# A change to a kernel

A Trainium2 kernel in raw Bass. Each change is traced through the code before it is run; then its result is given, and at the end why.

## The inputs

From the reference program:

~~~python
kernel_name = 'mk_adaln_d2_jaxref_r4_1f09a2'
~~~

The reference program's inputs, by name, type and shape:

~~~text
L0_attn_x: float32 [8, 512, 256]
L0_attn_W_ret: float32 [256, 256]
L0_attn_b_ret: float32 [256]
L0_attn_ln1_scale: float32 [256]
L0_attn_ln1_bias: float32 [256]
L0_attn_W1: float32 [256, 1024]
L0_attn_b1: float32 [1024]
L0_attn_W2: float32 [1024, 256]
L0_attn_b2: float32 [256]
L0_attn_ln2_scale: float32 [256]
L0_attn_ln2_bias: float32 [256]
L0_ffn_gate_w: float32 [256, 8]
L0_ffn_w1: float32 [8, 256, 128]
L0_ffn_b1: float32 [8, 128]
L0_ffn_w2: float32 [8, 128, 256]
L0_ffn_b2: float32 [8, 256]
L0_c: float32 [8, 256]
L0_wmod: float32 [256, 1536]
L1_attn_q_w: float32 [256, 256]
L1_attn_q_b: float32 [256]
L1_attn_k_w: float32 [256, 256]
L1_attn_k_b: float32 [256]
L1_attn_v_w: float32 [256, 256]
L1_attn_v_b: float32 [256]
L1_attn_o_w: float32 [256, 256]
L1_attn_o_b: float32 [256]
L1_attn_qn_scale: float32 [256]
L1_attn_kn_scale: float32 [256]
L1_ffn_sg_w: float32 [512, 256]
L1_ffn_su_w: float32 [512, 256]
L1_ffn_sd_w: float32 [256, 512]
L1_ffn_router_w: float32 [8, 256]
L1_ffn_routing_bias: float32 [8]
L1_ffn_wg: float32 [8, 512, 256]
L1_ffn_wu: float32 [8, 512, 256]
L1_ffn_wd: float32 [8, 256, 512]
L1_c: float32 [8, 256]
L1_wmod: float32 [256, 1536]
~~~

## The kernel

This version passes the check below. Parts that the changes do not touch are left out, as marked.

~~~python
from contextlib import ExitStack
import concourse.bass as bass
from concourse import mybir
F32 = mybir.dt.float32
F32R = mybir.dt.float32r
BF16 = mybir.dt.bfloat16
I32 = mybir.dt.int32
ALU = mybir.AluOpType
ACT = mybir.ActivationFunctionType
AX = mybir.AxisListType.X
P = 128
B, S, D = 8, 512, 256
NT = S // P
KC = D // P
# ... lines 15 to 37 left out
        last = pe.matmul(out, left(i), right(j), start=n == 0, stop=n == len(steps) - 1)
    return last
def is_first(b):
    return isinstance(b, int) and b == 0
class Core:
# ... lines 43 to 65 left out
    def sem(self, name):
        sem = self.nc.alloc_semaphore(name)
# ... lines 68 to 221 left out
def retention_part(c, a, front):
    nc = c.nc
    with ExitStack() as ctx:
# ... lines 225 to 272 left out
        next_done, nextT_done = c.sem("next_done"), c.sem("nextT_done")
# ... lines 274 to 283 left out
        with nc.Block() as block:
# ... lines 285 to 310 left out
            def _(pool):
# ... lines 312 to 330 left out
                def gate_tables(b, after):
                    pool.wait_ge(n1_done, after)
                    pool.wait_ge(c.start, 1)
                    if not is_first(b):
# ... lines 335 to 366 left out
            def _(pe):
# ... lines 368 to 388 left out
                def widen(b, ms):
                    for m in ms:
                        if m == 0:
                            pe.wait_ge(h1_split, b + 1)
                        if m >= 2 or not is_first(b):
# ... lines 394 to 416 left out
                def next_by_feature(b):
                    pe.wait_ge(next_done, b + 1)
# ... lines 419 to 468 left out
            def _(act):
                def modulate_x(b, to, *ks):
                    for k in ks:
# ... lines 472 to 487 left out
                def gelu(b, ms):
                    for m in ms:
                        act.wait_ge(in_done, MC * b + m + 1)
                        if not (is_first(b) and m < G_BUFS):
# ... lines 492 to 496 left out
                def tail(b):
                    act.wait_ge(c.start, 1)
                    act.wait_ge(nextT_done, b + 1)
                    if not is_first(b):
# ... lines 501 to 545 left out
            def _(dve):
# ... lines 547 to 612 left out
                def normalise_next(b, x_made):
                    dve.wait_ge(xT_done, x_made)
                    norm_next.apply(dve, b, xn_x, x_tile(b), next_done)
# ... lines 616 to 728 left out
def gelu_experts_part(c, front, load_next_weights, next_weights):
    nc = c.nc
    with ExitStack() as ctx:
# ... lines 732 to 751 left out
        (tables_set, head_done, h_split, coef_done, coefT_done, coefT_kept, bias_done, acc_set, up_done,
         g_done, hidden_split, down_done, acc_done, y_done, x_done, xn_done, xT_done, next_done, squares_done, kept, rms_done) = (
            c.sem("e0_" + n) for n in
            ("tables_set head_done h_split coef_done coefT_done coefT_kept bias_done acc_set up_done "
             "g_done hidden_split down_done acc_done y_done x_done xn_done xT_done next_done squares_done kept rms_done").split())
        with nc.Block() as block:
# ... lines 758 to 761 left out
            def _(pool):
                def take_coef(b):
                    if not is_first(b):
# ... lines 765 to 787 left out
            def _(pe):
                def up(b, e):
                    if e == 0:
                        pe.wait_ge(h_split, b + 1)
                    for n, (lo, _) in enumerate(CHUNKS):
                        if is_first(b) and e == lo:
                            pe.wait_ge(up_split, n + 1)
                    if e >= 2 or not is_first(b):
# ... lines 796 to 799 left out
                def down(b, e):
                    for n, (lo, _) in enumerate(CHUNKS):
                        if is_first(b) and e == lo:
                            pe.wait_ge(down_split, n + 1)
                    pe.wait_ge(hidden_split, E * b + e + 1)
                    if e >= 2 or not is_first(b):
# ... lines 806 to 825 left out
                def sum_squares(b):
                    pe.wait_ge(next_done, b + 1)
# ... lines 828 to 872 left out
            def _(act):
                def head_of_h(b):
                    if not is_first(b):
# ... lines 876 to 878 left out
                def keep_coefT(b):
                    act.wait_ge(coefT_done, b + 1)
                    if not is_first(b):
                        act.wait_ge(bias_done, b)
                    nc.scalar.activation(coefT[:], tp_ps[0:E, 0, :], ACT.Identity).then_inc(coefT_kept, 1)
                def gelu(b, e):
                    act.wait_ge(up_done, E * b + e + 1)
                    if e >= 2 or not is_first(b):
# ... lines 887 to 896 left out
                def modulate(b, k):
                    act.wait_ge(c.start, 1)
                    act.wait_ge(xT_done, b + 1)
                    shift, scale = c.mod[:, 1, SA, k, bass.ds(b, 1)], c.mod[:, 1, CA, k, bass.ds(b, 1)]
                    nc.scalar.activation(c.hT[:, k, b, :], tp_ps[:, k, :], ACT.Identity, bias=shift, scale=scale)
                    last = nc.scalar.activation(squares[:, k, :], tp_ps[:, k, :], ACT.Square, bias=shift, scale=scale)
                    if k == KC - 1:
                        last.then_inc(next_done, 1)
# ... lines 905 to 915 left out
                def iteration(b, first=False, final=False):
                    for e in range(E):
# ... lines 918 to 928 left out
                        if e in (5, 6) and not first:
                            modulate(b - 1, e - 5)
# ... lines 931 to 1052 left out
        self.earlier, self.every = cut(P, ("q",)), cut(P, ("q",))
# ... lines 1054 to 1164 left out
def attention_part(c, tables, ds, w_qk, w_v, w_o):
# ... lines 1166 to 1171 left out
    with ExitStack() as ctx:
# ... lines 1173 to 1198 left out
        (tables_set, strips_set, head_done, h_split, qk_done, v_done, qk_scaled, v_kept,
         cos_done, rot_done, sin_done, qT_done, kT_done, q_head_done, k_head_done, qT_kept, kT_kept, v_placed, score_done, sig_done,
         av_done, raw_kept, turned_done, denom_done, inv_done, heads_done, oT_done, o_head_done, o_split, proj_done, gated,
         x_biased, x_done, xn_done, xT_done, next_done, logits_done, logits_kept, gb_done) = (
            c.sem("at_" + n) for n in
            ("tables_set strips_set head_done h_split qk_done v_done qk_scaled v_kept "
             "cos_done rot_done sin_done qT_done kT_done q_head_done k_head_done qT_kept kT_kept v_placed score_done sig_done "
             "av_done raw_kept turned_done denom_done inv_done heads_done oT_done o_head_done o_split proj_done gated "
             "x_biased x_done xn_done xT_done next_done logits_done logits_kept gb_done").split())
# ... lines 1208 to 1210 left out
        def bank(b, t):
            return sc_ps[:, t - 2, :] if is_first(b) and t >= 2 else a_ps[:, t % 2, :]
        ranks = a_ps[:, 0, 2 * NT * E:3 * NT * E]
        def strips_bank(b, t, which):
            if is_first(b):
# ... lines 1216 to 1238 left out
        with nc.Block() as block:
# ... lines 1240 to 1252 left out
            def _(pool):
# ... lines 1254 to 1260 left out
                def times_cos(b, t):
                    if t >= 2 or not is_first(b):
# ... lines 1263 to 1280 left out
                def iteration(b, par, past, coming, early=False):
                    if coming:
                        place_values(b + 1, 1 - par, early)
                    if coming:
# ... lines 1285 to 1288 left out
                    if coming:
# ... lines 1290 to 1294 left out
                    if past:
                        norm.invert(pool, b - 1)
                    scatter(b, 3, 8)
                    scatter(b, 4, 10)
                    if coming:
                        times_cos(b + 1, 2)
                    scatter(b, 5, 11)
                    if coming:
                        times_cos(b + 1, 3)
                    scatter(b, 6, 13)
                    scatter(b, 7, 15)
                pool.memset(eps[:], LN_EPS)
                pool.memset(ones[:], 1.0)
                pool.memset(v_ones[:], 1.0).then_inc(tables_set, 1)
                pool.wait_ge(tables_set, 1)
                norm_last.invert(pool, 0)
                pool.memset(sign[:], 1.0)
                pool.memset(odd[:], 1.0).then_inc(strips_set, 1)
                pool.wait_ge(strips_set, 1)
                for m in range(QUAD):
                    pool.memset(sign[MW * m:MW * m + HD, :], -1.0)
                    last = pool.memset(odd[MW * m:MW * m + HD, :], 0.0)
                last.then_inc(strips_set, 1)
                pool.wait_ge(strips_set, 2)
                pool.wait_ge(tables_loaded, N_TABLES)
                place_values(0, 0, early=True)
                for t in range(NT):
                    times_cos(0, t)
                pool.wait_ge(last_kept, 1)
                nc.gpsimd.tensor_tensor(c.inv_rms[:, B - 1], c.mean_square[:, B - 1], c.neg_half[:, 0:NT], ALU.pow
                                        ).then_inc(last_kept, 1)
                iteration(0, 0, False, True, early=True)
                ds.set_tables(pool)
                for b in range(1, B):
                    iteration(b, b % 2, True, b < B - 1)
                bias_x(B - 1)
                norm.invert(pool, B - 1)
            @block.tensor
            def _(pe):
                def values(b, *ts):
                    for t in ts:
                        if t == 0:
                            pe.wait_ge(h_split, b + 1)
                            if b >= 3:
                                pe.wait_ge(logits_kept, b - 2)
                            if b >= 4:
                                pe.wait_ge(ds.placed, b - 3)
                        if t == 2 and b >= 4:
                            pe.wait_ge(ds.rows_kept, 2 * (b - 4) + 1)
                        last = product(nc.tensor, rows_of(a_ps, t),
                                       [(lambda i, k=k: h_parts[:, i, k, t * P:(t + 1) * P], lambda j, k=k: w_v[:, j, k, :])
                                        for k in range(KC)])
                    last.then_inc(v_done, 1)
                def queries_keys(b, t):
                    if t < 2:
                        pe.wait_ge(v_kept, 2 * b + t + 1)
                    if t == 1 and b >= 4:
                        pe.wait_ge(ds.rows_kept, 2 * (b - 3))
                    if t >= 2 and not is_first(b):
                        pe.wait_ge((qT_kept, kT_kept)[t - 2], NT * b + 2)
                    product(nc.tensor, bank(b, t),
                            [(lambda i, k=k: h_parts[:, i, k, t * P:(t + 1) * P], lambda j, k=k: w_qk[:, j, k, :])
                             for k in range(KC)]).then_inc(qk_done, 1)
                def by_feature(b, t, which):
                    kept = (qT_kept, kT_kept)[which]
                    pe.wait_ge(rot_done, NT * b + t + 1)
                    if is_first(b):
                        if which and t >= 2:
                            pe.wait_ge(kept, t - 1)
                    elif t % 2:
                        pe.wait_ge(kept, NT * b + t)
                    elif which:
                        pe.wait_ge(qk_scaled, NT * b + t + 2)
                    for quad in range(QUADS):
                        at = (which * QUADS + quad) * P
                        n = in_bank(b, quad)
                        last = nc.tensor.transpose(strips_bank(b, t, which)[:, n * P:(n + 1) * P],
                                                   twice(b, t)[:, at:at + P], c.ident[:])
                    last.then_inc((qT_done, kT_done)[which], 1)
                def scores(b, par, u):
# ... lines 1375 to 1381 stand in the diff
                    for part in (HEAD, REST):
                        for m in range(QUAD):
                            strip = slice(MW * m, MW * (m + 1))
                            last = nc.tensor.matmul(sc_ps[:, m, :], kT[strip, 2 * pair + quad % 2, k * P:(k + 1) * P],
                                                    qT[strip, part, 2 * pair + quad % 2, :], start=part == HEAD, stop=part == REST)
                    last.then_inc(score_done, 1)
                def attend(b, par, u):
                    quad, k = u // NT, u % NT
                    if u == 0:
                        pe.wait_ge(v_placed, b + 1)
                    if k == 0 and (quad >= 2 or not is_first(b)):
                        pe.wait_ge(heads_done, QUADS * b + quad - 1)
                    pe.wait_ge(sig_done, UNITS * b + u + 1)
                    for m in range(QUAD):
                        at = (QUAD * quad + m) * VW
                        last = nc.tensor.matmul(o_ps[MW * m:MW * (m + 1), quad % 2, :], v_ones[:, par, k, at:at + MW],
                                                wide[:, u % 2, m * S:(m + 1) * S], start=k == 0, stop=k == NT - 1)
                    last.then_inc(av_done, 1)
                def quad_by_token(b, quad):
                    pe.wait_ge(raw_kept, QUADS * b + quad + 1)
                    for t in range(NT):
                        last = nc.tensor.transpose(o_ps[:, quad % 2, t * P:(t + 1) * P],
                                                   o_raw[:, t * P:(t + 1) * P], c.ident[:])
                    last.then_inc(turned_done, 1)
                def output_by_feature(b, coming):
                    pe.wait_ge(heads_done, QUADS * (b + 1))
                    if coming:
                        pe.wait_ge(qk_scaled, NT * (b + 2) + 2)
                    transposes(nc.tensor, c, a_ps, rows_by_token(b)).then_inc(oT_done, 1)
                def project(b, *ts):
                    for t in ts:
                        if t == 0:
                            pe.wait_ge(o_split, b + 1)
                        last = product(nc.tensor, rows_of(a_ps, t),
                                       [(lambda i, k=k: o_parts[:, i, k, t * P:(t + 1) * P],
                                         lambda j, k=k: w_o[:, j, k, :]) for k in range(KC)])
                    if t == NT - 1:
                        last.then_inc(proj_done, 1)
                def next_by_feature(b, coming):
                    if coming:
                        pe.wait_ge(qT_kept, NT * (b + 3))
                        pe.wait_ge(kT_kept, NT * (b + 3))
                    pe.wait_ge(xn_done, b + 1)
                    transposes(nc.tensor, c, a_ps, rows_by_token(b)).then_inc(xT_done, 1)
                def route(b):
                    pe.wait_ge(next_done, b + 1)
                    for t in range(NT):
                        for k in range(KC):
                            last = nc.tensor.matmul(a_ps[:, 0, t * E:(t + 1) * E], c.hT[:, k, b, t * P:(t + 1) * P],
                                                    router_w[:, k, :], start=k == 0, stop=k == KC - 1)
                    last.then_inc(logits_done, 1)
                def iteration(b, par, past, coming):
                    for u in range(UNITS):
                        if u + 1 < UNITS:
                            scores(b, par, u + 1)
                        elif coming:
                            scores(b + 1, 1 - par, 0)
                        if u == 0 and b >= 2:
                            pe.wait_ge(next_done, b - 1)
                            if b >= 3:
                                ds.rank(pe, b - 3, ranks)
                            route(b - 2)
                            if b >= 3:
                                ds.make_rows(pe, b - 3, 0, a_ps[:, 1, :])
                        attend(b, par, u)
                        if u % NT == 1 and u > NT:
                            quad_by_token(b, u // NT - 1)
                        if past:
                            if u == 1:
                                quad_by_token(b - 1, QUADS - 1)
                            elif u == 4:
                                output_by_feature(b - 1, coming)
                            elif u == 6:
                                project(b - 1, 0, 1)
                            elif u == 7:
                                project(b - 1, 2, 3)
                            elif u == 14:
                                next_by_feature(b - 1, coming)
                        if b >= 3 and u == 2:
                            if coming:
# ... lines 1462 to 1464 left out
                        if not coming and u == 15:
                            pe.wait_ge(next_done, b)
                            ds.rank(pe, b - 2, ranks)
                            route(b - 1)
                            ds.make_rows(pe, b - 2, 0, a_ps[:, 1, :])
                        if coming:
                            if u == 0:
                                values(b + 1, 0, 1)
                            elif u == 1:
                                values(b + 1, 2, 3)
                            elif u in (2, 3):
                                queries_keys(b + 1, u - 2)
                            elif u in (8, 9):
                                if past and u == 8:
                                    pe.wait_ge(gated, b)
                                by_feature(b + 1, u - 8, 0)
                                by_feature(b + 1, u - 8, 1)
                            elif u in (10, 11):
                                queries_keys(b + 1, u - 8)
                            elif u in (12, 13):
                                by_feature(b + 1, u - 10, 0)
                                by_feature(b + 1, u - 10, 1)
                values(0, 0, 1)
                values(0, 2, 3)
                pe.wait_ge(last_rows_done, 1)
                transposes(nc.tensor, c, o_ps, xn_last).then_inc(last_turned, 1)
                for t in range(NT):
                    queries_keys(0, t)
                by_feature(0, 0, 0)
                by_feature(0, 0, 1)
                by_feature(0, 1, 0)
                by_feature(0, 1, 1)
                pe.wait_ge(last_h_done, 1)
                pe.wait_ge(tables_set, 1)
                for t in range(NT):
                    for k in range(KC):
                        last = nc.tensor.matmul(o_ps[:, 0, t:t + 1], last_squares[:, k, t * P:(t + 1) * P], ones[:],
                                                start=k == 0, stop=k == KC - 1)
                last.then_inc(last_squares_done, 1)
                by_feature(0, 2, 0)
                by_feature(0, 2, 1)
                by_feature(0, 3, 0)
                by_feature(0, 3, 1)
                scores(0, 0, 0)
                pe.wait_ge(tables_loaded, N_TABLES)
                pe.wait_ge(last_kept, 1)
                for b in range(B):
                    iteration(b, b % 2, b > 0, b < B - 1)
                ds.make_rows(pe, B - 3, 1, sc_ps[:, 0, :])
                quad_by_token(B - 1, QUADS - 1)
                ds.make_rows(pe, B - 2, 0, sc_ps[:, 1, :])
                ds.make_rows(pe, B - 2, 1, sc_ps[:, 2, :])
                pe.wait_ge(logits_kept, B - 1)
                pe.wait_ge(ds.placed, B - 2)
                pe.wait_ge(ds.rows_kept, 2 * (B - 3) + 1)
                output_by_feature(B - 1, False)
                project(B - 1, 0, 1, 2, 3)
                ds.rank(pe, B - 2, sc_ps[:, 3, 0:NT * E])
                next_by_feature(B - 1, False)
                route(B - 1)
            @block.scalar
            def _(act):
                def head_of_h(b):
                    if not is_first(b):
                        act.wait_ge(c.start, 1)
                        act.wait_ge(qk_done, NT * b)
                    nc.scalar.activation(h_parts[:, HEAD], c.hT[:, :, b, :], ACT.Copy).then_inc(head_done, 1)
                def sigmoids(b, u):
                    if u >= 2 or not is_first(b):
                        act.wait_ge(av_done, UNITS * b + u - 1)
                    act.wait_ge(score_done, UNITS * b + u + 1)
                    nc.scalar.activation(wide[:, u % 2, :], sc_ps[:].rearrange("p n s -> p (n s)"),
                                         ACT.Sigmoid, scale=float(HD) ** -0.5).then_inc(sig_done, 1)
                def heads_by_feature(b, t):
                    cols = slice(t * P, (t + 1) * P)
                    act.wait_ge(qT_done, NT * b + t + 1)
                    nc.scalar.activation(in_pairs(qT[:, HEAD])[:, pairs(b), :, cols], by_pairs(strips_bank(b, t, 0)), ACT.Identity,
                                         scale=sign[:, 0:1]).then_inc(q_head_done, 1)
                    act.wait_ge(kT_done, NT * b + t + 1)
                    nc.scalar.activation(in_pairs(kT[:])[:, pairs(b), :, cols], by_pairs(strips_bank(b, t, 1)), ACT.Copy
                                         ).then_inc(k_head_done, 1)
# ... lines 1546 to 1559 stand in the diff
                        if past and u == 5:
                            output_head(b - 1)
# ... lines 1562 to 1568 stand in the diff
                            ds.keep_rows(act, b - 3, u // 2, a_ps[:, 1, :])
                        if b >= 2 and u == 2:
                            act.wait_ge(logits_kept, b - 1)
                            ds.probabilities(act, b - 2)
                def modulate_last():
                    act.wait_ge(last_turned, 1)
                    for k in range(KC):
                        shift, scale = c.mod[:, 1, SA, k, B - 1:B], c.mod[:, 1, CA, k, B - 1:B]
                        nc.scalar.activation(c.hT[:, k, B - 1, :], o_ps[:, k, :], ACT.Identity, bias=shift, scale=scale)
                        last = nc.scalar.activation(last_squares[:, k, :], o_ps[:, k, :], ACT.Square, bias=shift, scale=scale)
                    last.then_inc(last_h_done, 1)
                head_of_h(0)
                nc.scalar.activation(spare[:], c.neg_half[:, 0:1], ACT.Sigmoid)
                modulate_last()
                act.wait_ge(strips_set, 2)
                for t in range(NT):
                    heads_by_feature(0, t)
                head_of_h(1)
                for b in range(B):
                    iteration(b, b % 2, b > 0, b < B - 1, h_after=b < B - 2)
                ds.keep_rows(act, B - 3, 0, a_ps[:, 1, :])
                ds.keep_rows(act, B - 3, 1, sc_ps[:, 0, :])
                output_head(B - 1)
                act.wait_ge(logits_kept, B - 1)
                ds.probabilities(act, B - 2)
                ds.keep_rows(act, B - 2, 0, sc_ps[:, 1, :])
                ds.keep_rows(act, B - 2, 1, sc_ps[:, 2, :])
                modulate(B - 1)
                act.wait_ge(logits_kept, B)
                ds.probabilities(act, B - 1)
            @block.vector
            def _(dve):
                def rest_of_h(b):
                    dve.wait_ge(head_done, b + 1)
                    nc.vector.tensor_tensor(h_parts[:, REST], c.hT[:, :, b, :], h_parts[:, HEAD].bitcast(F32),
                                            ALU.subtract).then_inc(h_split, 1)
                def rotate(b, t):
                    dve.wait_ge(c.start, 1)
                    dve.wait_ge(qk_done, NT * b + t + 1)
                    buf = t % 2
                    nc.vector.scalar_tensor_tensor(out=qk[:, buf, :], in0=bank(b, t),
                                                   scalar=c.inv_rms[:, b, t:t + 1], in1=qk_bias[:], op0=ALU.mult,
                                                   op1=ALU.add).then_inc(qk_scaled, 1)
                    dve.wait_ge(qk_scaled, NT * b + t + 1)
                    src = qk[:, buf, :].rearrange("p (h d two) -> p h d two", two=2, d=HD // 2)
                    to = turned[:, buf, :].rearrange("p (h d two) -> p h d two", two=2, d=HD // 2)
                    sines = sin[:, t, :].rearrange("p (d two) -> p d two", two=2)
                    for i in range(2):
                        last = nc.vector.tensor_tensor(to[:, :, :, i], src[:, :, :, 1 - i],
                                                       sines[:, :, i].unsqueeze(1).broadcast_to([P, 2 * H, HD // 2]),
                                                       ALU.mult)
                    last.then_inc(sin_done, 1)
                def add_turned(b, t):
                    buf = t % 2
                    dve.wait_ge(sin_done, NT * b + t + 1)
                    dve.wait_ge(cos_done, NT * b + t + 1)
                    if t % 2:
                        dve.wait_ge(v_placed, b + 1)
                    if t >= 2:
                        dve.wait_ge(kT_done, NT * b + t - 1)
                    cosines, sines = (heads_of(v[:, buf, :]).unsqueeze(2).broadcast_to([P, 2 * H, 2, HD])
                                      for v in (rotated, turned))
                    nc.vector.tensor_tensor(twice(b, t).rearrange("p (h u d) -> p h u d", u=2, d=HD), cosines, sines,
                                            ALU.add).then_inc(rot_done, 1)
                def keep_by_feature(b, t):
                    cols = slice(t * P, (t + 1) * P)
                    dve.wait_ge(q_head_done, NT * b + t + 1)
                    for quads, slots in stretches(b):
                        last = nc.vector.scalar_tensor_tensor(out=qT[:, REST, slots, cols],
                                                              in0=by_quads(strips_bank(b, t, 0))[:, quads],
                                                              scalar=sign[:, 0:1], in1=qT[:, HEAD, slots, cols].bitcast(F32),
                                                              op0=ALU.mult, op1=ALU.subtract)
                    last.then_inc(qT_kept, 1)
                    dve.wait_ge(k_head_done, NT * b + t + 1)
                    for quads, slots in stretches(b):
                        last = nc.vector.scalar_tensor_tensor(out=kT[:, slots, cols],
                                                              in0=by_quads(strips_bank(b, t, 1))[:, quads],
                                                              scalar=odd[:, 0:1], in1=kT[:, slots, cols].bitcast(F32),
                                                              op0=ALU.mult, op1=ALU.subtract)
                    last.then_inc(kT_kept, 1)
                def keep_values(b, half):
                    dve.wait_ge(v_done, 2 * b + half + 1)
                    nc.vector.tensor_tensor(rows_by_token(b)[:, 2 * half:2 * half + 2, :], a_ps[:, half, :].rearrange("p (t d) -> p t d", t=2),
                                            v_bias[:].unsqueeze(1).broadcast_to([P, 2, D]), ALU.add).then_inc(v_kept, 1)
                def keep_quad(b, quad):
                    dve.wait_ge(av_done, UNITS * b + NT * (quad + 1))
                    nc.vector.tensor_copy(o_raw[:], o_ps[:, quad % 2, :]).then_inc(raw_kept, 1)
                def divide_quad(b, quad):
                    dve.wait_ge(turned_done, QUADS * b + quad + 1)
                    buf = quad % 2
                    got = o_ps[:, buf, :].rearrange("p (n w) -> p n w", w=MW)
                    nc.vector.tensor_scalar(denom[:, buf, :], got[:, :, HD], SUM_EPS, None, ALU.add).then_inc(denom_done, 1)
                    dve.wait_ge(denom_done, QUADS * b + quad + 1)
                    nc.vector.reciprocal(inv_denom[:, buf, :], denom[:, buf, :]).then_inc(inv_done, 1)
                    dve.wait_ge(inv_done, QUADS * b + quad + 1)
                    nc.vector.tensor_tensor(
                        rows_by_token(b).rearrange("p t (q m d) -> p t q m d", q=QUADS, m=QUAD)[:, :, quad],
                        got[:, :, 0:HD].rearrange("p (t j) d -> p t j d", t=NT),
                        inv_denom[:, buf, :].rearrange("p (t j) -> p t j", t=NT).unsqueeze(3).broadcast_to([P, NT, QUAD, HD]),
                        ALU.mult).then_inc(heads_done, 1)
                def output_rest(b):
                    dve.wait_ge(o_head_done, b + 1)
                    nc.vector.tensor_tensor(o_parts[:, REST], a_ps[:], o_parts[:, HEAD].bitcast(F32),
                                            ALU.subtract).then_inc(o_split, 1)
                def gate_rows(b):
                    dve.wait_ge(c.constants, 48)
                    dve.wait_ge(proj_done, b + 1)
                    nc.vector.tensor_tensor(rows_by_token(b), a_ps[:].rearrange("p n (t d) -> p (n t) d", d=D),
                                            c.gate[:, b, :].unsqueeze(1).broadcast_to([P, NT, D]),
                                            ALU.mult).then_inc(gated, 1)
                def update_x(b):
                    dve.wait_ge(c.start, 1)
                    dve.wait_ge(gated, b + 1)
                    dve.wait_ge(x_biased, b + 1)
                    nc.vector.tensor_tensor(c.x[:, b], c.x[:, b], rows_by_token(b), ALU.add).then_inc(x_done, 1)
                def moments(b):
                    dve.wait_ge(c.start, 1)
                    dve.wait_ge(x_done, b + 1)
                    norm.gather(lambda t: c.x[:, b, t, :])
                    norm.aggregate(dve, b)
                def normalise(b):
                    norm.apply(dve, b, rows_by_token(b), lambda t: c.x[:, b, t, :], xn_done)
                def keep_logits(b):
                    dve.wait_ge(c.start, 1)
                    dve.wait_ge(logits_done, b + 1)
                    nc.vector.tensor_tensor(c.logits[:, b], a_ps[:, 0, 0:NT * E].rearrange("p (t e) -> p t e", t=NT),
                                            router_bias[:].unsqueeze(1).broadcast_to([P, NT, E]),
                                            ALU.add).then_inc(logits_kept, 1)
                def iteration(b, par, past, coming, h_after=True):
                    n, p = b + 1, b - 1
                    if past:
                        keep_quad(p, QUADS - 1)
                    if b >= 2:
                        keep_logits(b - 2)
                    if b >= 3:
                        ds.place_tokens(dve, b - 3, ranks)
                    if coming:
                        keep_values(n, 0)
                    if past:
                        divide_quad(p, QUADS - 1)
                    if coming:
                        keep_values(n, 1)
                        rotate(n, 0)
                        rotate(n, 1)
                    keep_quad(b, 0)
                    if coming:
                        add_turned(n, 0)
                    if past:
                        output_rest(p)
                    divide_quad(b, 0)
                    if coming:
                        add_turned(n, 1)
                    if past:
# ... lines 1722 to 1743 stand in the diff
                    divide_quad(b, 2)
                    if coming and h_after:
                        rest_of_h(b + 2)
                    if not coming:
                        keep_logits(p)
                        ds.place_tokens(dve, b - 2, ranks)
                norm_last.gather(lambda t: c.x[:, B - 1, t, :])
                norm_last.aggregate(dve, 0)
                rest_of_h(0)
                norm_last.apply(dve, 0, xn_last, lambda t: c.x[:, B - 1, t, :], last_rows_done)
                dve.wait_ge(tables_loaded, N_TABLES)
                keep_values(0, 0)
                keep_values(0, 1)
                rotate(0, 0)
                rotate(0, 1)
                add_turned(0, 0)
                add_turned(0, 1)
                rotate(0, 2)
                rotate(0, 3)
                dve.wait_ge(strips_set, 2)
                keep_by_feature(0, 0)
                keep_by_feature(0, 1)
                add_turned(0, 2)
                add_turned(0, 3)
                dve.wait_ge(last_squares_done, 1)
                nc.vector.tensor_scalar(c.mean_square[:, B - 1], o_ps[:, 0, 0:NT], 1.0 / D, RMS_EPS, ALU.mult,
                                        ALU.add).then_inc(last_kept, 1)
                keep_by_feature(0, 2)
                keep_by_feature(0, 3)
                rest_of_h(1)
                for b in range(B):
                    iteration(b, b % 2, b > 0, b < B - 1, h_after=b < B - 2)
                keep_quad(B - 1, QUADS - 1)
                divide_quad(B - 1, QUADS - 1)
                output_rest(B - 1)
                ds.choose(dve, B - 2)
                gate_rows(B - 1)
                update_x(B - 1)
                moments(B - 1)
                normalise(B - 1)
                ds.place_tokens(dve, B - 2, sc_ps[:, 3, 0:NT * E])
                keep_logits(B - 1)
def silu_experts_part(c, ds, a, out):
    nc = c.nc
    PARTS = 3
    CHUNK = (2 * KC * F1 + IC * D) // PARTS
    RUNGS = B * S // TS
    BEFORE = 5
    STEPS = B + TILES
    LAST_SET = TILES + 1
    TILE_BASE = BEFORE * IC
    LAST_BASE = TILE_BASE + 2 * TILES
    N = B * NT
    with ExitStack() as ctx:
        def sb(name, shape, dt=F32):
            return c.sb("e1_" + name, shape, dt, ctx)
        raw, w = sb("raw", [P, PARTS, CHUNK]), sb("w", [P, 2, 2, PARTS, CHUNK], F32R)
        h_parts, hidden = sb("h_parts", [P, 2, KC, S], F32R), sb("hidden", [P, 2, IC, S], F32R)
        gu_silu = sb("gu_silu", [P, 4 * S])
        silu = gu_silu[:, 0:2 * S].rearrange("p (u s) -> p u s", u=2)
        gu = gu_silu[:, 2 * S:].rearrange("p (u s) -> p u s", u=2)
        rows_in, y = sb("rows_in", [P, 2, TT, ROW]), sb("y", [P, 2, TT, D])
        sums_own = sb("sums", [P, 2, NT, D])
        sums = [sums_own[:, n] for n in range(2)] + [
            ds.rows_flat[:, n * NT * D:(n + 1) * NT * D].rearrange("p (t d) -> p t d", d=D) for n in range(2)]
        tile_expert, tile_base = sb("tile_expert", [P, TILES], I32), sb("tile_base", [P, TILES], I32)
        pads = sb("pads", [P, E], I32)
        of_tile = sb("of_tile", [P, TILES, E])
        row_coef, row_ids = sb("row_coef", [P, 2, TT]), sb("row_ids", [P, 2, TT], I32)
        weighted = sb("weighted", [P, TT, E])
        ladder, tile_numbers, expert_numbers = sb("ladder", [P, RUNGS]), sb("tile_numbers", [P, TILES]), sb("expert_numbers", [P, E])
        counts_i = sb("counts_i", [P, RUNGS + TILES + E], I32)
        ends, counts, shift, tiles_of, tiles_upto = (sb(v, [P, E]) for v in ("ends", "counts", "shift", "tiles_of", "tiles_upto"))
        tile_e, tile_shift = sb("tile_e", [P, TILES]), sb("tile_shift", [P, TILES])
        over = gu_silu[:, 2 * S:2 * S + E * RUNGS].rearrange("p (e k) -> p e k", e=E)
        below = gu_silu[:, 3 * S:3 * S + TILES * E].rearrange("p (j e) -> p j e", e=E)
        gate_ps = c.psum("e1_gate_ps", 2, ctx)
        up_ps = c.psum("e1_up_ps", 2, ctx)
        down_ps = c.psum("e1_down_ps", 2, ctx)
        tp_ps = c.psum("e1_tp_ps", 2, ctx)
# ... lines 1824 to 1846 left out
        with nc.Block() as block:
# ... lines 1848 to 2024 left out
            def _(act):
# ... lines 2026 to 2069 left out
                def tile(half, buf, early=False, last=False):
                    j = half * 2 + buf
                    if not is_first(j):
# ... lines 2073 to 2080 left out
                    if not is_first(j):
# ... lines 2082 to 2111 left out
            def _(dve):
# ... lines 2113 to 2182 left out
                def tile(half, buf, early=False, last=False):
                    j = half * 2 + buf
                    if not is_first(j):
# ... lines 2186 to 2346 left out
        both = np.stack([gate.T, up.T]).reshape(2, KC, P, 2, 2 * P).transpose(2, 3, 1, 0, 4).reshape(P, -1)
# ... lines 2348 to 2369 left out
~~~

## The check

Each version is built for the chip and then run in the instruction-level simulator with its race detector on. The run must end, and the outputs must be finite and agree with the reference within bounds. A version can fail by a data race, a semaphore race, a deadlock, NaN or inf, wrong values, a read of memory that it has not written, or a refusal by the build. The simulator fills memory that was never written with NaN and refuses most reads of bytes that still belong to an earlier tile. The race detector takes semaphore waits and drains, with what follows from them, as order. Queue order serves between TensorE's matmuls and transposes, except in the row-tile case below; on another engine it does not order a compute instruction's write after an earlier compute instruction's read, whatever the distance. It also counts as data races, when nothing orders them, two engines on one PSUM bank and 32-partition quadrant, reads included; two matmuls from different row tiles of one tiling mode into one bank and quadrant; and two Pool instructions in which different Q7 cores both read or both write the same 16 partitions, the cores being counted from each operand's start partition. A wait on an engine's compute instruction covers its earlier compute instructions. Most reads of SBUF or PSUM bytes last written under another tensor's name are refused, padding included.

## Change 1, to the kernel above

~~~diff
--- before.py
+++ after.py
@@ -1375,7 +1375,8 @@
                     quad, k = u // NT, u % NT
                     if u == 0:
                         pe.wait_ge(qT_kept, NT * (b + 1))
-                        pe.wait_ge(kT_kept, NT * (b + 1))
+                    if u < NT:
+                        pe.wait_ge(kT_kept, NT if is_first(b) else NT * b + u + 1)
                     if u or not is_first(b):
                         pe.wait_ge(sig_done, UNITS * b + u)
                     pair = pair_of(b, quad)
@@ -1546,14 +1547,15 @@
                 def output_head(b):
                     act.wait_ge(oT_done, b + 1)
                     nc.scalar.activation(o_parts[:, HEAD], a_ps[:], ACT.Copy).then_inc(o_head_done, 1)
-                def modulate(b):
+                def modulate(b, ks=range(KC)):
                     act.wait_ge(c.start, 1)
                     act.wait_ge(xT_done, b + 1)
-                    for k in range(KC):
+                    for k in ks:
                         last = nc.scalar.activation(c.hT[:, k, b, :], a_ps[:, k, :], ACT.Identity,
                                                     bias=c.mod[:, 1, SB, k, b:b + 1],
                                                     scale=c.mod[:, 1, CB, k, b:b + 1])
-                    last.then_inc(next_done, 1)
+                    if KC - 1 in ks:
+                        last.then_inc(next_done, 1)
                 def iteration(b, par, past, coming, h_after=True):
                     for u in range(UNITS):
                         sigmoids(b, u)
@@ -1562,7 +1564,9 @@
                         if coming and u in (9, 10, 13, 14):
                             heads_by_feature(b + 1, {9: 0, 10: 1, 13: 2, 14: 3}[u])
                         if past and u == 15:
-                            modulate(b - 1)
+                            modulate(b - 1, range(1) if coming else range(KC))
+                        if b >= 2 and u == 0:
+                            modulate(b - 2, range(1, KC))
                         if coming and h_after and u == 12:
                             head_of_h(b + 2)
                         if b >= 3 and u in (1, 3):
@@ -1722,22 +1726,24 @@
                         gate_rows(p)
                         update_x(p)
                     keep_quad(b, 1)
+                    if coming:
+                        keep_by_feature(n, 0)
                     if past:
                         moments(p)
                     if coming:
-                        keep_by_feature(n, 0)
                         keep_by_feature(n, 1)
                     divide_quad(b, 1)
                     if coming:
                         rotate(n, 2)
                         add_turned(n, 2)
                         rotate(n, 3)
+                    keep_quad(b, 2)
+                    if coming:
                         add_turned(n, 3)
+                        keep_by_feature(n, 2)
                     if past:
                         normalise(p)
-                    keep_quad(b, 2)
                     if coming:
-                        keep_by_feature(n, 2)
                         keep_by_feature(n, 3)
                     if b >= 2:
                         ds.choose(dve, b - 2)
~~~

### Trace

1. The hunks in order.
 - PE `scores`: `kT_kept` is now awaited for each u < NT, at `NT` when b = 0 and at `NT * b + u + 1` otherwise. It touches kT, qT and sc_ps.
 - ACT `modulate`: takes `ks` and increments `next_done` only when KC - 1 = 1 is in `ks`.
 - ACT `iteration`: at u = 15 only k = 0 is done while `coming`. At u = 0 with b >= 2, k = 1 of batch b-2 is done. It touches a_ps banks 0 and 1 and c.hT.
 - DVE `iteration`: `keep_by_feature(n, 0)` goes before `moments(p)`. `keep_quad(b, 2)` goes before `add_turned(n, 3)`. `keep_by_feature(n, 2)` goes before `normalise(p)`.

2. Operands of `scores`. Unit u reads `kT[strip, ..., k * P:(k + 1) * P]` with k = u % 4, and all 512 columns of qT. `keep_by_feature(b, t)` writes kT columns of t only and raises `kT_kept` to 4b+t+1. For b = 1: u = 0 needs 5, u = 1 needs 6, u = 2 needs 7, u = 3 needs 8, which are exactly the waits. Quads 1 to 3 come after u = 3 on PE, so every column has been awaited. qT keeps its full wait of 8 at u = 0. Batch 0 keeps the old total of 4, which matters because its strips may stand in sc_ps.

3. Did the removed full wait guard anything else? For b >= 1, `next_by_feature(b - 1, True)` at u = 14 waits `kT_kept` >= 4(b+2), so `scores(b + 1, 0)` at u = 15 finds everything kept. Only iteration 0 changes: `scores(1, 0)` waits qT_kept 8, and the DVE's k read of strips for t = 3 may still be running. Can PE overwrite that bank first? The return for b > 0 in `strips_bank` is left out; a_ps bank `which` is plausible. The next PE writes to a_ps are `values(2, 0, 1)` at u = 0 of iteration 1, after `pe.wait_ge(h_split, 3)`. `rest_of_h(2)` stands at the end of DVE iteration 0, after `keep_by_feature(1, 3)`. A wait on an engine's compute instruction covers its earlier compute instructions, so that read is finished. `values(2, 2, 3)` at u = 1 additionally follows `quad_by_token(0, 3)`, which waits raw_kept 4. `scores` itself writes only sc_ps, and `attend` only o_ps. The suspicion closes on `h_split`.

4. `next_done` counts. Iteration 1, u = 15: `modulate(0, range(1))`, no increment. Iteration 2, u = 0: `modulate(0, range(1, 2))`, next_done = 1. Iteration 4, u = 0 gives 3. Iteration 7, u = 0: batch 5, next_done = 6; u = 15: `modulate(6, range(KC))`, 7. The tail gives 8 for batch 7. Each batch gets both k, in order, and one increment.

5. Is bank 1 intact until the late read? xT(b-1) is written by PE at u = 14 of iteration b. After it PE issues `scores(b + 1, 0)`, `attend(b, 15)`, then `scores(b + 1, 1)`, and next `pe.wait_ge(next_done, b)` (in iteration b+1 the argument is b'-1). `rank`, `route`, `make_rows` and `values` all follow that wait. On DVE, `keep_logits(b - 1)` waits logits_done, set after `route`; `keep_values` waits v_done, later still. The readers of strips were awaited through `kT_kept` before xT was written. ACT's own `keep_rows` at u = 1 follows in its queue and reads what PE makes after the wait. The Trainium skill's PSUM page counts any two engines in one bank and quadrant as a collision, even reads; none meets this read among the printed lines.

6. Does the late modulate deadlock? In iteration b, ACT first does `sigmoids(b, 0)`: av_done >= 16b-1 is `attend(b-1, 14)`, and score_done 16b+1 is `scores(b, 0)` from u = 15 of the previous trip. Both precede PE's wait on next_done. PE's `scores(b, 1)` waits sig_done 16b+1, also given before modulate. ACT then does k = 1, and PE goes on. In the last trip PE waits next_done 7 at u = 15; ACT's `sigmoids(7, 15)` needs `scores(7, 15)`, issued at PE u = 14. No cycle.

7. c.hT. `route(b-2)` reads both k after next_done. The earlier reads of c.hT[b-2] by `head_of_h` and `rest_of_h` finished before the queries whose results led to x_done and xT_done for this batch, so xT_done still covers them. The bias and scale are single columns as before, and the ACT read of PSUM into SBUF is the same form.

8. DVE, the first move. `keep_by_feature(n, 0)` needs ACT's u = 9, which needs PE's by_feature at u = 8. PE there needs `gated` b and rot_done 4n+1, both earlier on DVE, and `attend(b, 8)` needs heads_done 4b+1 from `divide_quad(b, 0)`, earlier too. At u = 9 `quad_by_token(b, 1)` needs `keep_quad(b, 1)`, still before. Pool's `norm.invert(b-1)` now gets the moments later. `times_cos(n, 2)` stands behind it, but the DVE uses cos_done 4n+3 only in `add_turned(n, 2)`, after moments. No printed dependency of PE's u = 8 or ACT's u = 9 lies behind the invert. The body of `scatter` is left out.

9. The second move. `keep_quad(b, 2)` waits av_done 16b+12, which is `attend(b, 11)`. `rotate(n, 3)` ahead of it already waited on `queries_keys(n, 3)`, issued by PE after `attend(b, 11)`; the wait is already met. o_raw was last read by the transposes of quad 1, covered by turned_done in `divide_quad(b, 1)`. Bank 0 of o_ps is next written by `quad_by_token(b, 2)` after raw_kept 4b+3, while `attend(b, 12)` writes bank 1. In iteration 7, attend 8 needs heads_done 29, from `divide_quad(7, 0)`, and `quad_by_token(7, 1)` at u = 9 needs raw_kept 30, from `keep_quad(7, 1)`, both earlier on DVE.

10. The third move. `keep_by_feature(n, 2)` waits ACT's u = 13, needing `scores(b, 13)` and `by_feature(n, 2)` at PE u = 12. That needs rot_done 4n+3 and qk_scaled 4n+4, both given before `keep_quad(b, 2)`. `by_feature(n, 3)` at u = 13 needs kept 4n+3, now given sooner, and rot_done 4n+4 from `add_turned(n, 3)`, ahead of it on DVE. `normalise(p)` then waits on Pool, and xn_done reaches PE at u = 14. `keep_by_feature(n, 3)` needs ACT's u = 14, whose `scores(b, 14)` PE issued at u = 13. The chain runs forward.

11. Do the moved DVE bodies share memory? The keeps write qT and kT; moments and normalise write statistics and rows_by_token(p). `add_turned(n, 3)` still precedes normalise. Every keep carries its own q_head_done and k_head_done waits, so none leans on moments or normalise. The waits for normalise become a superset of the old ones. Its scratch is in left-out lines.

12. Weighing. The riskiest new access is ACT's late read of a_ps bank 1 at u = 0; `pe.wait_ge(next_done, b - 1)`, ahead of `rank`, `route` and `make_rows`, closes it. The next is the unawaited last kT keep of batch 1, closed by `h_split` in `values(2, 0, 1)`. Nothing found fails, so the forecast is that the version passes, with a small remainder for the omitted scatter and strips lines.

Verdict before the run: it passes the check (chance of passing: 88 in 100).

### Result

The version passed the check. It also gave the right result on a Trainium2 chip.

## Why change 1 passed

A near version failed with a data race:

~~~text
PsumBankConflict: PSUM bank conflict (core 0): PE WRITE(at_sc_ps) and the earlier DVE READ(at_sc_ps) both use PSUM bank 5, partitions 0-31, and nothing orders them: the earlier instruction is DVE instruction #1080 and engine PE is only synchronized with DVE instructions through #1079.
[cut]
~~~

From that version to this one:

~~~diff
--- before.py
+++ after.py
@@ -1377,5 +1377,5 @@
                         pe.wait_ge(qT_kept, NT * (b + 1))
                     if u < NT:
-                        pe.wait_ge(kT_kept, NT * b + u + 1)
+                        pe.wait_ge(kT_kept, NT if is_first(b) else NT * b + u + 1)
                     if u or not is_first(b):
                         pe.wait_ge(sig_done, UNITS * b + u)
~~~

The easiest place to break was `scores(0, 0, 0)`, which writes every bank of `sc_ps`. In batch 0 the transposed strips also stand partly there, as the message's DVE READ(at_sc_ps) shows. `keep_by_feature(0, 3)` reads them for q, increments `qT_kept`, then reads them for k.

The near version waited `NT * b + u + 1`, which is 1 at b = 0, u = 0. `pe.wait_ge(qT_kept, NT * (b + 1))` asks for 4 and covers DVE work through the last q keep. The k keep of t = 3 comes later, and nothing ordered it. That fits "synchronized with DVE instructions through #1079" against #1080: likely the last q keep and a k keep behind it, since the message names no source lines. `NT if is_first(b)` asks for 4, so the k read has ended before PE writes.

The rule comes from the message and the stated check, and the skill's PSUM page agrees: two engines on one bank and quadrant need an order, reads included. For b >= 1, unit u reads only kT columns of k = u, and the waits 4b + u + 1 cover exactly those. The split `modulate` holds through `pe.wait_ge(next_done, b - 1)`, which stands before PE rewrites a_ps.

The trace in hindsight. The forecast was right. Step 2 decided it: batch 0 keeps the total of 4 because its strips "may stand in sc_ps"; the near run confirms both. Step 12 ranked the late a_ps read and the last kT keep of batch 1 above that place, though the near run failed at batch 0. Recounted: `next_done` reaches 6 at iteration 7, u = 0, then 7, then 8; `next_by_feature(b - 1, True)` waits 4(b + 2); `keep_quad(b, 2)` waits 16b + 12.

Step 3 guessed the strips bank for b > 0, step 8 left `scatter` open, and step 11 left normalise's scratch open. The pass settles these doubts for the simulator, and the chip run gave the right result.

To carry over. When a wait is narrowed to the slice an instruction reads, check also what the old total protected at its output, above all in a first trip where another engine's last read may still be in the PSUM banks about to be written.
